# A change to a kernel

A Trainium2 kernel in raw Bass. Each change is traced through the code before it is run; then its result is given, and at the end why.

## The inputs

From the reference program:

~~~python
kernel_name = 'mk_flamingo_gated_d4_seqx_r4_c07a69'
~~~

The reference program's inputs, by name, type and shape:

~~~text
x: float32 [32, 112, 256]
ctx_1024: float32 [32, 375, 256]
mask_BxS2_bk0: bool [32, 375]
mask_BxSxS2_fk0: float32 [32, 112, 375]
mask_BxS2_bf1: bool [32, 375]
mask_BxSxS2_ik1: int32 [32, 112, 375]
g_xattn: float32 [4]
g_ffn: float32 [4]
L0_xattn_Wq: float32 [256, 256]
L0_xattn_bq: float32 [256]
L0_xattn_Wk: float32 [256, 256]
L0_xattn_bk: float32 [256]
L0_xattn_Wo: float32 [256, 256]
L0_xattn_bo: float32 [256]
L0_ffn_Wr: float32 [256, 8]
L0_ffn_norm_w: float32 [8, 256]
L0_ffn_Wg: float32 [8, 256, 512]
L0_ffn_Wu: float32 [8, 256, 512]
L0_ffn_Wd: float32 [8, 512, 256]
L0_ffn_f_norm: float32 [256]
L0_ffn_fWg: float32 [256, 128]
L0_ffn_fWu: float32 [256, 128]
L0_ffn_fWd: float32 [128, 256]
L1_ffn_ew: float32 [6, 3]
L1_ffn_act_w: float32 [6]
L1_ffn_We: float32 [20, 256, 256]
L1_ffn_be: float32 [20, 256]
L1_ffn_Wq: float32 [6, 256, 256]
L1_ffn_Wk: float32 [6, 256, 256]
L1_ffn_Wv: float32 [6, 256, 256]
L1_ffn_Wo: float32 [6, 256, 256]
L1_ffn_ln_g: float32 [256]
L1_ffn_ln_b: float32 [256]
L2_xattn_Wq: float32 [256, 256]
L2_xattn_bq: float32 [256]
L2_xattn_Wk: float32 [256, 256]
L2_xattn_bk: float32 [256]
L2_xattn_Wv: float32 [256, 256]
L2_xattn_bv: float32 [256]
L2_xattn_Wo: float32 [256, 256]
L2_xattn_bo: float32 [256]
L2_ffn_ternary_weight: int32 [256, 256]
L2_ffn_bias: float32 [256]
L2_ffn_act_scale: float32 []
L3_xattn_gamma: float32 [256]
L3_xattn_beta: float32 [256]
L3_ffn_router_w: float32 [8, 256]
L3_ffn_router_b: float32 [8]
L3_ffn_expert_weights: float32 [8, 256, 256]
~~~

## The kernel

This version passes the check below. Parts that the changes do not touch are left out, as marked.

~~~python
import concourse.bass as bass
from concourse import mybir
from itertools import count as counter
F32 = mybir.dt.float32
U32 = mybir.dt.uint32
I32 = mybir.dt.int32
U8 = mybir.dt.uint8
ALU = mybir.AluOpType
ACT = mybir.ActivationFunctionType
AX = mybir.AxisListType
B, S, D, L = 32, 112, 256, 375
P = 128
# ... lines 13 to 25 left out
def sb(nc, name, shape, dtype):
    return nc.alloc_sbuf_tensor(f"{name}_{next(SERIAL)}", shape, dtype)
# ... lines 28 to 128 left out
def first_attention(k, m):
    nc = k.nc
    CT, XR, AHEAD, LAG = 4, 4, 10, 3
    with nc.cleanup_on_exit():
# ... lines 133 to 152 left out
        add = sb(nc, "add", [S, 2, L], F32)
# ... lines 154 to 163 left out
        names = ("stats_done mean_done eps_added rstd_done normed bias_added xn_transposed xn_t_copied q_done q_copied qbk_copied mask_copied masks_done "
                 "scores_done logits_done probs_done probs_transposed probs_t_copied att_done att_copied out_done inv_done gain_done residual_done")
        s = {n: sem(nc, n) for n in names.split()}
        ctx_loaded = [sem(nc, f"ctx{j}_loaded") for j in range(NB)]
        with nc.Block() as block:
            @block.sync
            def _(sp):
# ... lines 171 to 175 left out
                for j in range(CT, B):
                    sp.wait_ge(s["scores_done"], j - CT + 1)
# ... lines 178 to 194 left out
            def _(pool):
                def norm_scale(g):
                    cut = slice(g * GROUP, (g + 1) * GROUP)
                    pool.wait_ge(s["mean_done"], (g + 1) * GROUP)
                    pool.tensor_scalar(var_eps[:, cut], mean_var[:, cut, 1], LN_EPS, None, ALU.add).then_inc(s["eps_added"], 1)
                    pool.wait_ge(s["eps_added"], g + 1)
                    pool.tensor_tensor(rstd[:, cut], var_eps[:, cut], k.neg_half[0:S, 0:GROUP], ALU.pow).then_inc(s["rstd_done"], 1)
# ... lines 202 to 212 left out
                def add_bias(j):
                    x = batch(k.x_sb, j)
                    pool.wait_ge(s["normed"], j + 1)
# ... lines 216 to 236 left out
            def _(dve):
                def statistics(j):
# ... lines 239 to 242 left out
                    dve.bn_stats(stats[:, j, :], batch(k.x_sb, j)).then_inc(s["stats_done"], 1)
                    dve.wait_ge(s["stats_done"], j + 1)
                    dve.bn_aggr(mean_var[:, j, :], stats[:, j, :]).then_inc(s["mean_done"], 1)
                def norm(j):
                    dve.wait_ge(s["rstd_done"], j // GROUP + 1)
                    dve.wait_ge(s["mean_done"], j + 1)
                    if j >= XR:
                        dve.wait_ge(s["xn_transposed"], j - XR + 1)
                    dve.tensor_scalar(xn[:, j % XR, :], batch(k.x_sb, j), mean_var[:, j, 0:1], rstd[:, j:j + 1], ALU.subtract, ALU.mult).then_inc(s["normed"], 1)
# ... lines 252 to 254 left out
                def mask_scores(j):
                    u, v = j % 2, j % LAG
                    dve.wait_ge(s["scores_done"], j + 1)
# ... lines 258 to 260 left out
                    dve.tensor_tensor_reduce(out=probs[:, v, :], in0=k.ps[0:S, SCORE + u, 0:L], in1=add[:, u, :], scale=1.0, scalar=BIG,
# ... lines 262 to 274 left out
                def out_statistics(j):
                    dve.wait_ge(s["residual_done"], j + 1)
                    dve.bn_stats(m.stats[:, j, :], batch(k.x_sb, j)).then_inc(m.s["stats_done"], 1)
                def out_mean(j):
                    dve.wait_ge(m.s["stats_done"], j + 1)
                    dve.bn_aggr(m.mean_var[:, j, :], m.stats[:, j, :]).then_inc(m.s["mean_done"], 1)
# ... lines 281 to 319 left out
            def _(act):
                def copy_xn(j):
                    u = j % 2
                    act.wait_ge(s["xn_transposed"], j + 1)
                    if j >= 2:
                        act.wait_ge(s["q_done"], j - 1)
                    act.activation(xn_t[:, u, :, :], k.ps[:, XNT, 0:DC * S].rearrange("p (c q) -> p c q", c=DC), ACT.Copy).then_inc(s["xn_t_copied"], 1)
                def copy_q(j):
                    u = j % 2
                    act.wait_ge(s["q_done"], j + 1)
                    if j >= 2:
                        act.wait_ge(s["scores_done"], j - 1)
                    for a in range(DC):
                        ins = act.activation(q_t[:, u, a, :], k.ps[:, Q, a * S:(a + 1) * S], ACT.Identity, bias=w.c0[:, a:a + 1])
                    ins.then_inc(s["q_copied"], 1)
                def exp(j):
                    v = j % LAG
                    act.wait_ge(s["logits_done"], j + 1)
                    act.activation(probs[:, v, :], probs[:, v, :], ACT.Exp, bias=neg_top[:, v:v + 1], scale=-1.0,
# ... lines 339 to 359 left out
                for j in range(B + LAG):
# ... lines 361 to 372 left out
                    if j == 20:
                        act.wait_ge(m.s["shared_loaded"], 80)
                        for c in range(DC):
                            act.activation(m.fwu[:, c, :], m.fwu[:, c, :], ACT.Copy, scale=m.f_norm[:, c:c + 1])
            @block.tensor
            def _(pe):
                def transpose_xn(j):
                    pe.wait_ge(s["normed"], j + 1)
                    if j:
                        pe.wait_ge(s["xn_t_copied"], j)
                    for c in range(DC):
                        mm = pe.transpose(k.ps[:, XNT, c * S:(c + 1) * S], xn[:, j % XR, c * P:(c + 1) * P], k.ident[0:S, 0:S])
                    mm.then_inc(s["xn_transposed"], 1)
                def project_q(j):
                    u = j % 2
                    pe.wait_ge(s["xn_t_copied"], j + 1)
# ... lines 389 to 397 left out
                def scores(j):
# ... lines 399 to 405 left out
                    mm.then_inc(s["scores_done"], 1)
# ... lines 407 to 452 left out
def masked_attention(k):
    nc = k.nc
    layer = 3
    SCALE = D ** -0.5
    MASKED = 9e15
    CT, MR, LAG, XR, AHEAD = 4, 3, 3, 4, 10
    mask_dram = k.inputs["mask_BxSxS2_ik1"]
    with nc.cleanup_on_exit():
        mask_in = sb(nc, "mask_in", [S, MR, 2, L], I32)
# ... lines 462 to 470 left out
        add = sb(nc, "add", [S, 2, L], F32)
# ... lines 472 to 485 left out
        names = ("rows_loaded rows_scaled stats_done mean_done eps_added rstd_done normed xn_transposed xn_t_copied scores_done masked_ready sized add_done "
                 "kept_done logits_done probs_done probs_transposed probs_t_copied att_done gain_done residual_done "
# ... lines 488 to 491 left out
        mask_loaded = [sem(nc, f"mask{j}_loaded") for j in range(MR)]
        with nc.Block() as block:
            @block.sync
            def _(sp):
                def load_masks(q):
                    if q >= MR:
                        sp.wait_ge(s["sized"], 2 * (q - MR + 1))
                    sp.dma_start(mask_in[:, q % MR, :, :], mask_dram[q, :, 0:2 * L].rearrange("s (u l) -> s u l", u=2)).then_inc(mask_loaded[q % MR], 16)
                def load_ctx_t(j):
                    if j >= CT:
                        sp.wait_ge(s["scores_done"], j - CT + 1)
# ... lines 503 to 510 left out
            def _(pool):
                def norm_scale(g):
                    cut = slice(g * GROUP, (g + 1) * GROUP)
                    pool.wait_ge(s["mean_done"], (g + 1) * GROUP)
                    pool.tensor_scalar(var_eps[:, cut], mean_var[:, cut, 1], LN_EPS, None, ALU.add).then_inc(s["eps_added"], 1)
                    pool.wait_ge(s["eps_added"], g + 1)
                    pool.tensor_tensor(rstd[:, cut], var_eps[:, cut], k.neg_half[0:S, 0:GROUP], ALU.pow).then_inc(s["rstd_done"], 1)
                def add_beta(j):
# ... lines 519 to 521 left out
                    pool.wait_ge(s["normed"], j + 1)
# ... lines 523 to 543 left out
            def _(dve):
                def statistics(j):
                    dve.bn_stats(stats[:, j, :], batch(k.x_sb, j)).then_inc(s["stats_done"], 1)
                    dve.wait_ge(s["stats_done"], j + 1)
                    dve.bn_aggr(mean_var[:, j, :], stats[:, j, :]).then_inc(s["mean_done"], 1)
                def norm(j):
                    dve.wait_ge(s["rstd_done"], j // GROUP + 1)
                    dve.wait_ge(s["mean_done"], j + 1)
                    if j >= XR:
                        dve.wait_ge(s["xn_transposed"], j - XR + 1)
                    dve.tensor_scalar(xn[:, j % XR, :], batch(k.x_sb, j), mean_var[:, j, 0:1], rstd[:, j:j + 1], ALU.subtract, ALU.mult).then_inc(s["normed"], 1)
                def mask_scores(j):
                    u, v = j % 2, j % LAG
                    dve.wait_ge(s["scores_done"], j + 1)
                    dve.wait_ge(s["add_done"], j + 1)
                    if j >= 2:
                        dve.wait_ge(s["logits_done"], j - 1)
                    dve.scalar_tensor_tensor(kept[:, u, :], add[:, u, :], 0.0, k.ps[0:S, SCORE + u, 0:L], ALU.is_equal, ALU.mult).then_inc(s["kept_done"], 1)
                    dve.wait_ge(s["kept_done"], j + 1)
                    if j >= LAG:
                        dve.wait_ge(s["probs_transposed"], j - LAG + 1)
                    dve.tensor_tensor_reduce(out=probs[:, v, :], in0=kept[:, u, :], in1=add[:, u, :], scale=1.0, scalar=BIG,
# ... lines 566 to 607 left out
            def _(act):
                def add_mask(j):
                    u = j % 2
                    act.wait_ge(mask_loaded[j // 2 % MR], 16 * (j // 2 // MR + 1))
                    act.activation(size[:, u, :], mask_in[:, j // 2 % MR, u, :], ACT.Abs).then_inc(s["sized"], 1)
# ... lines 613 to 615 left out
                    act.activation(add[:, u, :], size[:, u, :], ACT.Relu, bias=masked[:, :], scale=-MASKED).then_inc(s["add_done"], 1)
                def copy_xn(j):
                    u = j % 2
                    act.wait_ge(s["xn_transposed"], j + 1)
                    if j >= 2:
                        act.wait_ge(s["scores_done"], j - 1)
                    act.activation(xn_t[:, u, :, :], k.ps[:, XNT + u, 0:DC * S].rearrange("p (c q) -> p c q", c=DC), ACT.Copy,
                                   scale=-SCALE).then_inc(s["xn_t_copied"], 1)
                def exp(j):
                    v = j % LAG
                    act.wait_ge(s["logits_done"], j + 1)
                    act.activation(probs[:, v, :], probs[:, v, :], ACT.Exp, bias=neg_top[:, v:v + 1], scale=-1.0,
# ... lines 628 to 654 left out
            def _(pe):
                def transpose_xn(j):
                    u = j % 2
                    pe.wait_ge(s["normed"], j + 1)
                    if j >= 2:
                        pe.wait_ge(s["xn_t_copied"], j - 1)
                    for c in range(DC):
                        mm = pe.transpose(k.ps[:, XNT + u, c * S:(c + 1) * S], xn[:, j % XR, c * P:(c + 1) * P], k.ident[0:S, 0:S])
                    mm.then_inc(s["xn_transposed"], 1)
                def scores(j):
                    u = j % 2
                    pe.wait_ge(s["xn_t_copied"], j + 1)
                    pe.wait_ge(ctx_t_loaded[j % CT], 16 * (j // CT + 1))
                    if j >= 2:
                        pe.wait_ge(s["kept_done"], j - 1)
                    for c in range(DC):
                        mm = pe.matmul(k.ps[0:S, SCORE + u, 0:L], xn_t[:, u, c, :], ctx_t[:, j % CT, c, :], start=c == 0, stop=c == DC - 1)
                    mm.then_inc(s["scores_done"], 1)
# ... lines 673 to 710 left out
def mixture_weights(k, w):
# ... lines 712 to 733 left out
    names = "shared_loaded norms_loaded iota_ready tables_done gate_scaled up_scaled stats_done mean_done scale_step xr_scales_done r_invs_done"
    w.s = {n: sem(nc, n) for n in names.split()}
def token_scales(k, w, pool, g, part):
# ... lines 737 to 739 left out
    if part == 0:
        pool.wait_ge(s["mean_done"], (g + 1) * G)
# ... lines 742 to 752 left out
def route_tokens(k, w):
# ... lines 754 to 756 left out
    with nc.cleanup_on_exit():
# ... lines 758 to 784 left out
        names = ("normed transposed xt_copied logits_done logits_read exps_done best_found routes_done places_done places_read dve_step put_ready "
                 "gate_done gated_done up_done hidden_done down_done self_added added")
        s = {n: sem(nc, n) for n in names.split()}
        scattered = [sem(nc, f"scattered{g}") for g in range(GROUPS)]
        with nc.Block() as block:
# ... lines 790 to 809 left out
            def _(dve):
# ... lines 811 to 817 left out
                def normalise(g):
# ... lines 819 to 823 left out
                    for j in range(G):
                        x = g * G + j
                        dve.tensor_scalar(xr[:, g % 2, j, :], k.x_sb[:, x, :], w.mean_var[:, x, 0:1], w.xr_scale[:, x:x + 1],
                                          ALU.subtract, ALU.mult).then_inc(s["normed"], 1)
# ... lines 828 to 858 left out
                def find_rows(g):
                    dve.wait_ge(s["places_done"], g + 1)
                    place_ps = k.ps[0:S, PLACES, 0:G * E].rearrange("p (g e) -> p g e", g=G)
                    dve.tensor_scalar(late[:, :, :], place_ps, float(CAPACITY), None, ALU.is_ge)
# ... lines 863 to 894 left out
                def add_shared(g):
                    for j in range(G):
# ... lines 897 to 901 left out
                        dve.scalar_tensor_tensor(x, k.ps[0:S, DOWN + pair % 2, u * D:(u + 1) * D], shared_coef[:, j:j + 1], x,
                                                 ALU.mult, ALU.add).then_inc(s["added"], 1)
# ... lines 904 to 940 left out
            def _(pe):
                def transpose(g):
                    for q in range(4):
# ... lines 944 to 947 left out
                        for i in range(HJ):
                            if c == 0:
                                pe.wait_ge(s["normed"], G * g + h * HJ + i + 1)
# ... lines 951 to 981 left out
                def down(g):
                    for p in range(G // 2):
                        n = G // 2 * g + p
                        pe.wait_ge(s["hidden_done"], GH * g + 2 * p // HJ + 1)
                        if n >= 2:
                            pe.wait_ge(s["added"], 2 * (n - 1))
# ... lines 988 to 1002 left out
def run_experts(k, w):
# ... lines 1004 to 1006 left out
    with nc.cleanup_on_exit():
# ... lines 1008 to 1017 left out
        with nc.Block() as block:
# ... lines 1019 to 1031 left out
            def _(act):
                def copy_rows(u):
# ... lines 1034 to 1038 left out
                    for c in range(DC):
                        ins = act.activation(rows_t[:, u % 2, c, :], k.ps[:, RT + c, :], ACT.Copy, scale=w.norm[:, u // UNITS_E, c:c + 1])
# ... lines 1041 to 1052 left out
                    if u >= 2:
                        dve.wait_ge(rows_out[u - 2], 16)
                    for b in range(2):
                        dve.wait_ge(s["down_done"], 2 * u + b + 1)
                        dve.tensor_copy(out[:, u % 2, 2 * b:2 * b + 2, :], k.ps[:, DOWN + b, :].rearrange("p (t d) -> p t d", t=2)).then_inc(s["out_copied"], 1)
                for n in range(N * FC):
                    u, f = divmod(n, FC)
                    dve.wait_ge(s["gated_done"], n + 1)
                    dve.wait_ge(s["up_done"], n + 1)
                    if u >= 2 and f == 0:
                        dve.wait_ge(s["down_done"], 2 * (u - 1))
                    dve.tensor_tensor(hidden[:, u % 2, f, :], gated[:, n % 2, :], k.ps[:, UP + n % 2, :], ALU.mult).then_inc(s["hidden_done"], 1)
                    if f == 1 and u:
                        copy_out(u - 1)
                copy_out(N - 1)
            @block.tensor
            def _(pe):
                def transpose(u):
                    pe.wait_ge(rows_in[u], 16)
                    if u:
                        pe.wait_ge(s["rows_copied"], u)
                    for c in range(DC):
                        for t in range(TILES):
                            mm = pe.transpose(k.ps[:, RT + c, t * P:(t + 1) * P], rows[:, u % 2, t, c * P:(c + 1) * P], k.ident[:, :])
                    mm.then_inc(s["transposed"], 1)
                def down(u):
                    for t in range(TILES):
                        if t % 2 == 0 and u:
                            pe.wait_ge(s["out_copied"], 2 * (u - 1) + t // 2 + 1)
                        for f in range(FC):
                            if t == 0:
                                pe.wait_ge(s["hidden_done"], u * FC + f + 1)
                            mm = pe.matmul(k.ps[:, DOWN + t // 2, t % 2 * D:(t % 2 + 1) * D], hidden[:, u % 2, f, t * P:(t + 1) * P],
                                           w.wd[:, u // UNITS_E, f, :], start=f == 0, stop=f == FC - 1)
                        if t % 2:
                            mm.then_inc(s["down_done"], 1)
                transpose(0)
                for n in range(N * FC):
                    u, f = divmod(n, FC)
                    e = u // UNITS_E
                    if f == 0:
                        pe.wait_ge(w.expert_loaded[e], 48)
                        pe.wait_ge(s["rows_copied"], u + 1)
                    if n >= 2:
                        pe.wait_ge(s["gated_done"], n - 1)
                    for c in range(DC):
                        mm = pe.matmul(k.ps[:, GATE + n % 2, :], w.wg[:, e, c, f * P:(f + 1) * P], rows_t[:, u % 2, c, :], start=c == 0, stop=c == DC - 1)
                    mm.then_inc(s["gate_done"], 1)
                    if n >= 2:
                        pe.wait_ge(s["hidden_done"], n - 1)
                    for c in range(DC):
                        mm = pe.matmul(k.ps[:, UP + n % 2, :], w.wu[:, e, c, f * P:(f + 1) * P], rows_t[:, u % 2, c, :], start=c == 0, stop=c == DC - 1)
                    mm.then_inc(s["up_done"], 1)
                    if f == 0 and u:
                        down(u - 1)
                    if f == 1 and u + 1 < N:
                        transpose(u + 1)
                down(N - 1)
# ... lines 1111 to 1116 stand in the diff
    group_of = [g for g, (j0, j1) in enumerate(GROUPS) for _ in range(j0, j1)]
    mask_dram = k.inputs["mask_BxSxS2_fk0"]
    with nc.cleanup_on_exit():
        mask_in = sb(nc, "mask_in", [S, MR, 2, L], F32)
# ... lines 1121 to 1126 stand in the diff
        rstd = sb(nc, "rstd", [S, B], F32)
        xn = sb(nc, "xn", [S, XR, D], F32)
        xn_t = sb(nc, "xn_t", [P, 2, DC, S], F32)
        keep = sb(nc, "keep", [S, 2, L], F32)
        add = sb(nc, "add", [S, 2, L], F32)
        kept = sb(nc, "kept", [S, 2, L], F32)
        probs = sb(nc, "probs", [S, LAG, L], F32)
        neg_top = sb(nc, "neg_top", [S, LAG], F32)
        row_sum = sb(nc, "row_sum", [S, B], F32)
# ... lines 1136 to 1142 stand in the diff
        ctx_loaded = [sem(nc, f"ctx{j}_loaded") for j in range(NB)]
        ctx_t_loaded = [sem(nc, f"ctx_t{j}_loaded") for j in range(CT)]
        mask_loaded = [sem(nc, f"mask{j}_loaded") for j in range(MR)]
        with nc.Block() as block:
            @block.sync
# ... lines 1148 to 1154 stand in the diff
                    if j >= CT:
                        sp.wait_ge(s["scores_done"], j - CT + 1)
                    sp.dma_start(ctx_t[:, j % CT, :, :], k.ctx_t_dram[j]).then_inc(ctx_t_loaded[j % CT], 16)
                def load_ctx(j):
                    sp.wait_ge(s["att_done"], j - NB + 1)
                    sp.dma_start(k.ctx_sb[:, j % NB, :, :], k.inputs["ctx_1024"][j % B]).then_inc(ctx_loaded[j % NB], 16)
                for j in range(B + NB):
                    if j % 2 == 0 and j < B:
                        load_masks(j // 2)
                    if j < B:
                        load_ctx_t(j)
                    if j >= NB:
                        load_ctx(j)
                for j in range(NB):
                    sp.wait_ge(ctx_loaded[j], 16 * (B // NB))
            @block.gpsimd
            def _(pool):
                def fetch(j):
                    if j >= FR:
                        pool.wait_ge(s["added"], TOP_K * (j - FR + 1))
                    for r in range(TOP_K):
                        pool.indirect_dma_start(fetched[:, j % FR, r, :], None, k.outputs[:, :],
                                                bass.IndirectOffsetOnAxis(ap=w.fetch_at[:, r, j:j + 1], axis=0)).then_inc(fetch_loaded[j % FR], 16)
                def norm_scale(g):
                    j0, j1 = GROUPS[g]
                    cut = slice(j0, j1)
                    pool.wait_ge(s["mean_done"], j1)
# ... lines 1182 to 1199 stand in the diff
                norm_scale(2)
# ... lines 1201 to 1208 stand in the diff
                        fetch(j + FETCH_LEAD)
            @block.vector
            def _(dve):
                def add_fetched(j):
                    x = batch(k.x_sb, j)
                    dve.wait_ge(fetch_loaded[j % FR], 16 * TOP_K * (j // FR + 1))
                    for r in range(TOP_K):
                        if r:
                            dve.wait_ge(s["added"], TOP_K * j + r)
                        dve.scalar_tensor_tensor(x, fetched[:, j % FR, r, :], w.coef[:, r, j:j + 1], x, ALU.mult, ALU.add).then_inc(s["added"], 1)
                def statistics(j):
                    dve.wait_ge(s["added"], TOP_K * (j + 1))
                    dve.bn_stats(stats[:, j, :], batch(k.x_sb, j)).then_inc(s["stats_done"], 1)
                    dve.wait_ge(s["stats_done"], j + 1)
                    dve.bn_aggr(mean_var[:, j, :], stats[:, j, :]).then_inc(s["mean_done"], 1)
                def norm(j):
                    dve.wait_ge(s["rstd_done"], group_of[j] + 1)
                    dve.wait_ge(s["mean_done"], j + 1)
                    if j >= XR:
                        dve.wait_ge(s["xn_transposed"], j - XR + 1)
                    dve.tensor_scalar(xn[:, j % XR, :], batch(k.x_sb, j), mean_var[:, j, 0:1], rstd[:, j:j + 1], ALU.subtract, ALU.mult).then_inc(s["normed"], 1)
                def mask_scores(j):
                    u, v = j % 2, j % LAG
                    dve.wait_ge(s["scores_done"], j + 1)
                    dve.wait_ge(s["keep_done"], j + 1)
                    if j >= 2:
                        dve.wait_ge(s["logits_done"], j - 1)
                    dve.scalar_tensor_tensor(kept[:, u, :], k.ps[0:S, SCORE + u, 0:L], -1.0, keep[:, u, :], ALU.add, ALU.mult).then_inc(s["kept_done"], 1)
                    dve.wait_ge(s["kept_done"], j + 1)
                    dve.wait_ge(s["add_done"], j + 1)
                    if j >= LAG:
                        dve.wait_ge(s["probs_transposed"], j - LAG + 1)
                    dve.tensor_tensor_reduce(out=probs[:, v, :], in0=kept[:, u, :], in1=add[:, u, :], scale=1.0, scalar=BIG,
                                             op0=ALU.add, op1=ALU.min, accum_out=neg_top[:, v:v + 1]).then_inc(s["logits_done"], 1)
                def row_gain(j):
                    cut = slice(j, j + 1)
                    dve.wait_ge(s["probs_done"], j + 1)
                    dve.tensor_scalar(row_sum[:, cut], row_sum[:, cut], 1e-30, None, ALU.max).then_inc(s["sum_cut"], 1)
                    dve.wait_ge(s["sum_cut"], j + 1)
                    dve.reciprocal(gain[:, cut], row_sum[:, cut]).then_inc(s["gain_done"], 1)
                def residual(j):
                    x = batch(k.x_sb, j)
# ... lines 1251 to 1257 stand in the diff
                    if j == 1:
                        norm(0)
                for j in range(1, XR):
                    norm(j)
                for j in range(4, ADD_LEAD):
                    add_fetched(j)
                    statistics(j)
                for j in range(B + LAG + 1):
                    if j < B:
                        mask_scores(j)
                    if 0 <= j - LAG + 1 < B:
                        row_gain(j - LAG + 1)
                    if 0 <= j - LAG < B:
                        residual(j - LAG)
                    if j + XR < B:
                        norm(j + XR)
                    if j + ADD_LEAD < B:
                        add_fetched(j + ADD_LEAD)
                        statistics(j + ADD_LEAD)
            @block.scalar
            def _(act):
                def add_mask(j):
                    u = j % 2
                    act.wait_ge(mask_loaded[j // 2 % MR], 16 * (j // 2 // MR + 1))
# ... lines 1282 to 1287 stand in the diff
                    if j >= 2:
                        act.wait_ge(s["scores_done"], j - 1)
                    act.activation(xn_t[:, u, :, :], k.ps[:, XNT + u, 0:DC * S].rearrange("p (c q) -> p c q", c=DC), ACT.Copy,
                                   scale=-SCALE).then_inc(s["xn_t_copied"], 1)
                def exp(j):
                    v = j % LAG
                    act.wait_ge(s["logits_done"], j + 1)
                    act.activation(probs[:, v, :], probs[:, v, :], ACT.Exp, bias=neg_top[:, v:v + 1], scale=-1.0,
                                   accum_out=row_sum[:, j:j + 1]).then_inc(s["probs_done"], 1)
                def copy_probs_t(j):
                    u = j % 2
                    act.wait_ge(s["probs_transposed"], j + 1)
                    if j >= 2:
# ... lines 1301 to 1308 stand in the diff
                        copy_xn(j + 1)
                    if 0 <= j - 2 < B:
# ... lines 1311 to 1316 stand in the diff
            def _(pe):
                def transpose_xn(j):
                    u = j % 2
                    pe.wait_ge(s["normed"], j + 1)
                    if j >= 2:
                        pe.wait_ge(s["xn_t_copied"], j - 1)
                    for c in range(DC):
                        mm = pe.transpose(k.ps[:, XNT + u, c * S:(c + 1) * S], xn[:, j % XR, c * P:(c + 1) * P], k.ident[0:S, 0:S])
                    mm.then_inc(s["xn_transposed"], 1)
                def scores(j):
                    u = j % 2
                    pe.wait_ge(s["xn_t_copied"], j + 1)
                    pe.wait_ge(ctx_t_loaded[j % CT], 16 * (j // CT + 1))
                    if j >= 2:
                        pe.wait_ge(s["kept_done"], j - 1)
                    for c in range(DC):
                        mm = pe.matmul(k.ps[0:S, SCORE + u, 0:L], xn_t[:, u, c, :], ctx_t[:, j % CT, c, :], start=c == 0, stop=c == DC - 1)
                    mm.then_inc(s["scores_done"], 1)
                def transpose_probs(j):
                    u = j % 2
                    pe.wait_ge(s["probs_done"], j + 1)
                    if j >= 2:
                        pe.wait_ge(s["probs_t_copied"], j - 1)
                    for r in range(KC):
                        mm = pe.transpose(k.ps[0:KR, PT + u, r * S:(r + 1) * S], probs[:, j % LAG, r:L:KC], k.ident[0:S, 0:S])
                    mm.then_inc(s["probs_transposed"], 1)
                def attend(j):
                    u = j % 2
                    if j >= NB:
                        pe.wait_ge(ctx_loaded[j % NB], 16 * (j // NB))
                    pe.wait_ge(s["probs_t_copied"], j + 1)
                    if j >= 2:
                        pe.wait_ge(s["residual_done"], j - 1)
                    for r in range(KC):
                        mm = pe.matmul(k.ps[0:S, OUT + u, 0:D], probs_t[:, u, r, :], k.ctx_sb[0:KR, j % NB, r, :], start=r == 0, stop=r == KC - 1)
                    mm.then_inc(s["att_done"], 1)
                transpose_xn(0)
                for j in range(B + LAG):
                    if j + 1 < B:
                        transpose_xn(j + 1)
                    if 0 <= j - 2 < B:
                        transpose_probs(j - 2)
                    if j < B:
                        scores(j)
                    if 0 <= j - 2 < B:
                        attend(j - 2)
def mixture_of_experts(k, w):
    nc = k.nc
    with nc.cleanup_on_exit():
        w.wg = sb(nc, "wg", [P, E, DC, F], F32)
        w.wu = sb(nc, "wu", [P, E, DC, F], F32)
        w.wd = sb(nc, "wd", [P, E, FC, D], F32)
        w.expert_loaded = [sem(nc, f"expert{e}_loaded") for e in range(E)]
        route_tokens(k, w)
        run_experts(k, w)
NODES, HEADS, HD = 6, 8, D // 8
EDGES = 20
PAIR = 2
# ... lines 1375 to 1387 left out
def searched_weights(k, w):
# ... lines 1389 to 1391 left out
    with nc.cleanup_on_exit():
# ... lines 1393 to 1412 left out
        with nc.Block() as block:
# ... lines 1414 to 1424 left out
            def _(act):
# ... lines 1426 to 1431 left out
                for c in range(NODES):
                    act.wait_ge(node_loaded[c], 112)
                    act.activation(w.wq[:, c, :, :], we[:, c % RING, 0, :, :], ACT.Copy, scale=ew[:, 3 * c:3 * c + 1])
                    act.activation(w.wo[:, c, :, :], w.wo[:, c, :, :], ACT.Copy, scale=act_w[:, c:c + 1]).then_inc(wo_scaled, 1)
# ... lines 1436 to 1507 left out
def searched_network(k):
    nc = k.nc
    edges = searched_edges()
    with nc.cleanup_on_exit():
# ... lines 1512 to 1561 left out
        names = ("stats_done mean_done eps_added rstd_done normed in_stats_done in_mean_done in_eps_added in_rstd_done in_normed "
                 "input_transposed input_copied qh_done kh_done v_done qh_copied kh_copied v_copied scores_done top_done diff_done "
# ... lines 1564 to 1566 left out
        with nc.Block() as block:
            @block.gpsimd
            def _(pool):
# ... lines 1570 to 1601 left out
                pool.wait_ge(s["mean_done"], NB)
                pool.tensor_scalar(var_eps[:, :], mean_var[:, :, 1], LN_EPS, None, ALU.add).then_inc(s["eps_added"], 1)
                pool.wait_ge(s["eps_added"], 1)
                pool.tensor_tensor(rstd[:, :], var_eps[:, :], k.neg_half[0:S, 0:NB], ALU.pow).then_inc(s["rstd_done"], 1)
# ... lines 1606 to 1611 left out
            def _(dve):
                for j in range(NB):
                    dve.bn_stats(stats[:, j, :], batch(k.x_sb, j)).then_inc(s["stats_done"], 1)
                for j in range(NB):
                    dve.wait_ge(s["stats_done"], j + 1)
                    dve.bn_aggr(mean_var[:, j, :], stats[:, j, :]).then_inc(s["mean_done"], 1)
                dve.wait_ge(s["mean_done"], NB)
                dve.wait_ge(s["rstd_done"], 1)
                for j in range(NB):
                    dve.tensor_scalar(first_input(j // PAIR)[:, j % PAIR, :], batch(k.x_sb, j), mean_var[:, j, 0:1], rstd[:, j:j + 1],
                                      ALU.subtract, ALU.mult).then_inc(s["normed"], 1)
# ... lines 1623 to 1627 left out
                def subtract_top(m):
                    scores = k.ps[0:S, SCORE:SCORE + 4, 0:PAIR * HQ * S].rearrange("p r (g t) -> p r g t", t=S)
                    dve.wait_ge(s["scores_done"], m + 1)
# ... lines 1631 to 1680 left out
            def _(act):
# ... lines 1682 to 1691 left out
                def with_bias(out, bank, bias, c):
                    for a in range(DC):
                        ins = act.activation(out[:, a, :], k.ps[:, bank, a * PS:(a + 1) * PS], ACT.Identity, bias=bias[:, c, a:a + 1])
                    return ins
                def copy_qk(m):
                    c = place(m)[1]
                    act.wait_ge(s["kh_done"], m + 1)
                    if m:
                        act.wait_ge(s["scores_done"], m)
# ... lines 1701 to 1719 left out
                def exp(m):
                    act.wait_ge(s["diff_done"], m + 1)
                    act.activation(probs[:, m % 2, :, :, :], probs[:, m % 2, :, :, :], ACT.Exp, scale=HD ** -0.5).then_inc(s["probs_done"], 1)
# ... lines 1723 to 1741 left out
            def _(pe):
                def transpose_input(g):
                    if g < STREAMS:
                        pe.wait_ge(s["normed"], PAIR * (g + 1))
# ... lines 1746 to 1811 left out
                def scores(m):
# ... lines 1813 to 1825 left out
                    mm.then_inc(s["scores_done"], 1)
# ... lines 1827 to 1941 left out
def many_headed_attention(k):
    nc = k.nc
    with nc.cleanup_on_exit():
# ... lines 1945 to 1965 left out
        add = sb(nc, "add", [S, 2, L], F32)
# ... lines 1967 to 1976 left out
        names = ("stats_done mean_done eps_added rstd_done normed bias_added mask_copied masks_done xn_transposed xn_t_copied q_done q_masked "
                 "k_done k_copied v01_done v01_copied v2_done v2_copied scores_done logits_done probs_done head_transposed even_copied odd_copied "
                 " att_done raw_copied raw_transposed inv_done att_normed att_transposed att_t_copied out_done residual_done")
        s = {n: sem(nc, n) for n in names.split()}
        with nc.Block() as block:
# ... lines 1982 to 1987 left out
            def _(pool):
                pool.wait_ge(w.pad_loaded, 16)
                for j in range(B):
                    u = j % 2
                    x = batch(k.x_sb, j)
                    pool.wait_ge(s["mean_done"], j + 1)
                    pool.tensor_scalar(var_eps[:, u:u + 1], mean_var[:, u, 1:2], LN_EPS, None, ALU.add).then_inc(s["eps_added"], 1)
                    pool.wait_ge(s["eps_added"], j + 1)
                    pool.tensor_tensor(rstd[:, u:u + 1], var_eps[:, u:u + 1], k.neg_half[0:S, 0:1], ALU.pow).then_inc(s["rstd_done"], 1)
                    pool.wait_ge(s["rstd_done"], j + 1)
                    if j >= 2:
                        pool.wait_ge(s["xn_transposed"], j - 1)
                    pool.tensor_scalar(xn[:, u, :], x, mean_var[:, u, 0:1], rstd[:, u:u + 1], ALU.subtract, ALU.mult).then_inc(s["normed"], 1)
# ... lines 2001 to 2007 left out
            def _(dve):
                def statistics(j):
                    if j >= 2:
                        dve.wait_ge(s["normed"], j - 1)
                    dve.bn_stats(stats[:, j % 2, :], batch(k.x_sb, j)).then_inc(s["stats_done"], 1)
                    dve.wait_ge(s["stats_done"], j + 1)
                    dve.bn_aggr(mean_var[:, j % 2, :], stats[:, j % 2, :]).then_inc(s["mean_done"], 1)
# ... lines 2015 to 2020 left out
                def mask_scores(n):
                    j, u = n // UNITS, n % 3
                    dve.wait_ge(s["scores_done"], n + 1)
# ... lines 2024 to 2026 left out
                    for h in range(UNIT):
                        dve.tensor_tensor_reduce(out=probs[:, u, h, :], in0=k.ps[0:S, SCORE + h, 0:L], in1=add[:, j % 2, :], scale=1.0, scalar=BIG,
# ... lines 2029 to 2073 left out
            def _(act):
                def exp(n, half):
                    u = n % 3
                    for h in range(2 * half, 2 * half + 2):
                        act.wait_ge(s["logits_done"], UNIT * n + h + 1)
                        act.activation(probs[:, u, h, :], probs[:, u, h, :], ACT.Exp, bias=neg_top[:, u, h:h + 1], scale=-1.0).then_inc(s["probs_done"], 1)
# ... lines 2080 to 2084 left out
                def copy_xn(j):
                    act.wait_ge(s["xn_transposed"], j + 1)
                    act.activation(xn_t[:, :, :], k.ps[:, SMALL, D:D + DC * S].rearrange("p (a t) -> p a t", a=DC), ACT.Copy).then_inc(s["xn_t_copied"], 1)
                def copy_k(j, a):
                    act.wait_ge(s["k_done"], DC * j + a + 1)
                    act.activation(k_t[:, j % 2, a, :], k.ps[:, SMALL, 0:L], ACT.Identity, bias=w.bk[:, a:a + 1]).then_inc(s["k_copied"], 1)
# ... lines 2091 to 2095 left out
                def copy_v2(j):
                    act.wait_ge(s["v2_done"], j + 1)
                    if j + 1 < B:
                        act.wait_ge(s["xn_transposed"], j + 2)
# ... lines 2100 to 2131 left out
            def _(pe):
                def scores(n):
# ... lines 2134 to 2142 left out
                    mm.then_inc(s["scores_done"], 1)
# ... lines 2144 to 2179 left out
                def transpose_xn(j):
                    pe.wait_ge(s["normed"], j + 1)
                    for a in range(DC):
                        mm = pe.transpose(k.ps[:, SMALL, D + a * S:D + (a + 1) * S], xn[:, j % 2, a * P:(a + 1) * P], k.ident[0:S, 0:S])
                    mm.then_inc(s["xn_transposed"], 1)
                def project_k(j, a):
                    if a == 0:
                        pe.wait_ge(w.ctx_t_loaded[j % 2], 16 * (j // 2 + 1))
                        pe.wait_ge(s["xn_t_copied"], j + 1)
# ... lines 2189 to 2254 left out
def ternary_layer(k):
    nc = k.nc
    PAIRS = B // 2
    AHEAD = 6
    GROUPS = ((0, 2), (2, 6), (6, 11), (11, 16))
    XT, OUT, OUTS, W = 0, 2, 4, 7
    with nc.cleanup_on_exit():
        names = ("weights_loaded rows_loaded shifted scale_cut inverted weights_transposed weights_copied stats_done mean_done eps_added "
                 "rstd_done scales_done shifts_done normed clipped rounded transposed copied masked guarded out_done residual_done")
# ... lines 2264 to 2267 left out
        bias = sb(nc, "bias", [1, 2 * D], F32)
        scale = sb(nc, "scale", [P, 1], F32)
# ... lines 2270 to 2281 left out
        with nc.Block() as block:
            @block.sync
            def _(sp):
                sp.dma_start(ternary_i[:, :, :], k.inputs["L2_ffn_ternary_weight"]).then_inc(s["weights_loaded"], 16)
                sp.dma_start(scale[:, :], row(k.inputs["L2_ffn_act_scale"]).partition_broadcast(P)).then_inc(s["rows_loaded"], 16)
                for u in range(2):
                    sp.dma_start(bias[:, u * D:(u + 1) * D], row(k.inputs["L2_ffn_bias"])).then_inc(s["rows_loaded"], 16)
            @block.gpsimd
            def _(pool):
                for g, (p0, p1) in enumerate(GROUPS):
                    cut = slice(2 * p0, 2 * p1)
                    pool.wait_ge(s["mean_done"], 2 * p1)
                    pool.tensor_scalar(var_eps[:, cut], mean_var[:, cut, 1], LN_EPS, None, ALU.add).then_inc(s["eps_added"], 1)
                    pool.wait_ge(s["eps_added"], g + 1)
                    pool.tensor_tensor(rstd[:, cut], var_eps[:, cut], k.neg_half[0:S, 0:2 * (p1 - p0)], ALU.pow).then_inc(s["rstd_done"], 1)
                    pool.wait_ge(s["rstd_done"], g + 1)
# ... lines 2298 to 2305 left out
            def _(act):
                def normalise(p):
# ... lines 2308 to 2310 left out
                    for u in range(2):
                        j = 2 * p + u
                        ins = act.activation(normal[:, p % 4, u, :], k.x_sb[:, j, :], ACT.Identity, bias=shift[:, j:j + 1], scale=gain[:, j:j + 1])
                    ins.then_inc(s["normed"], 1)
                def copy(p):
# ... lines 2316 to 2318 left out
                    act.activation(steps_t[:, p % 3, :], k.ps[:, XT + p % 2, 0:2 * DC * S], ACT.Copy, scale=scale[:, :]).then_inc(s["copied"], 1)
                pipeline(PAIRS, [(normalise, 0), (copy, 2)])
            @block.vector
            def _(dve):
                def statistics(p):
                    for j in (2 * p, 2 * p + 1):
                        dve.bn_stats(stats[:, j, :], k.x_sb[:, j, :]).then_inc(s["stats_done"], 1)
                def means(p):
                    for j in (2 * p, 2 * p + 1):
                        dve.wait_ge(s["stats_done"], j + 1)
                        dve.bn_aggr(mean_var[:, j, :], stats[:, j, :]).then_inc(s["mean_done"], 1)
                def clip(p):
                    t = normal[:, p % 4, :, :]
                    dve.wait_ge(s["normed"], p + 1)
# ... lines 2333 to 2356 left out
                dve.tensor_scalar(scale[:, :], scale[:, :], 1e-5, None, ALU.max).then_inc(s["scale_cut"], 1)
                dve.wait_ge(s["scale_cut"], 1)
                dve.reciprocal(inv_scale[:, :], scale[:, :]).then_inc(s["inverted"], 1)
# ... lines 2360 to 2383 left out
            def _(pe):
# ... lines 2385 to 2398 left out
                def add_bias(p):
# ... lines 2400 to 2403 left out
                    pe.matmul(k.ps[0:S, OUT + p % OUTS, :], k.ones[0:1, 0:S], bias[:, :], start=True, stop=False)
# ... lines 2405 to 2416 left out
def routed_layer(k):
    nc = k.nc
    with nc.cleanup_on_exit():
# ... lines 2420 to 2476 left out
        names = ("stats_done mean_done eps_added rstd_done normed transposed xt_copied logits_done exps_ready exps_done dve_step "
                 "best_found weights_done experts_done added")
        s = {n: sem(nc, n) for n in names.split()}
        with nc.Block() as block:
            @block.sync
            def _(sp):
                for j in range(0, B, 2):
                    sp.wait_ge(s["added"], E3 * (j + 2))
                    sp.dma_start(k.out[j:j + 2].rearrange("b s d -> s b d"), k.x_sb[:, j:j + 2, :]).then_inc(k.stored, 16)
            @block.gpsimd
            def _(pool):
                for g in range(HALVES):
                    cut = slice(g * BODY, (g + 1) * BODY)
                    pool.wait_ge(s["mean_done"], BODY * (g + 1))
                    pool.tensor_scalar(var_eps[:, cut], mean_var[:, cut, 1], LN_EPS, None, ALU.add).then_inc(s["eps_added"], 1)
                    pool.wait_ge(s["eps_added"], g + 1)
                    pool.tensor_tensor(rstd[:, cut], var_eps[:, cut], k.neg_half[0:S, 0:BODY], ALU.pow).then_inc(s["rstd_done"], 1)
            @block.vector
            def _(dve):
# ... lines 2496 to 2502 left out
                def statistics(j):
                    dve.bn_stats(stats[:, j, :], batch(k.x_sb, j)).then_inc(s["stats_done"], 1)
                    if j:
                        dve.wait_ge(s["stats_done"], j)
                        dve.bn_aggr(mean_var[:, j - 1, :], stats[:, j - 1, :]).then_inc(s["mean_done"], 1)
                def last_mean(j):
                    dve.wait_ge(s["stats_done"], j + 1)
                    dve.bn_aggr(mean_var[:, j, :], stats[:, j, :]).then_inc(s["mean_done"], 1)
                def norm(j):
                    dve.wait_ge(s["rstd_done"], j // BODY + 1)
                    dve.wait_ge(s["mean_done"], j + 1)
                    if j >= 2:
                        dve.wait_ge(s["transposed"], j - 1)
                    dve.tensor_scalar(xn[:, j % 2, :], batch(k.x_sb, j), mean_var[:, j, 0:1], rstd[:, j:j + 1], ALU.subtract, ALU.mult).then_inc(s["normed"], 1)
# ... lines 2517 to 2550 left out
                def scale(g):
# ... lines 2552 to 2559 left out
                def add_experts(j):
                    for e in range(0, E3, TWO):
                        for t in range(TWO):
                            for u in range(2):
# ... lines 2564 to 2567 left out
                                if n >= 2:
                                    dve.wait_ge(s["added"], n - 1)
                                at = (j // 2 * (E3 // TWO) + e // TWO) * 2 + u
                                dve.scalar_tensor_tensor(x, k.ps[0:S, Y + at % YB, t * D:(t + 1) * D], weight[:, j + u, e + t:e + t + 1], x,
                                                         ALU.mult, ALU.add).then_inc(s["added"], 1)
# ... lines 2573 to 2583 left out
                scale(0)
                dve.wait_ge(s["weights_done"], 1)
                for j in range(0, BODY, 2):
                    add_experts(j)
                    if j < 4:
                        for i in range(BODY + 4 * j, BODY + 4 * j + 8):
                            dve.bn_stats(stats[:, i, :], batch(k.x_sb, i)).then_inc(s["stats_done"], 1)
                        for i in range(BODY + 4 * j, BODY + 4 * j + 8):
                            dve.wait_ge(s["stats_done"], i + 1)
                            dve.bn_aggr(mean_var[:, i, :], stats[:, i, :]).then_inc(s["mean_done"], 1)
# ... lines 2594 to 2605 left out
                    elif j == 14:
                        scale(1)
# ... lines 2608 to 2620 left out
            def _(pe):
                def transpose(j):
                    pe.wait_ge(s["normed"], j + 1)
# ... lines 2624 to 2636 left out
                def experts(j):
                    for e in range(0, E3, TWO):
                        for u in range(2):
                            at = (j // 2 * (E3 // TWO) + e // TWO) * 2 + u
                            if at >= YB:
                                before = at - YB
                                pair, w = divmod(before, E3)
                                pe.wait_ge(s["added"], pair * E3 * 2 + (w // 2 * TWO + TWO - 1) * 2 + w % 2 + 1)
# ... lines 2645 to 2665 left out
def build(nc, k):
    k.nc = nc
    with nc.cleanup_on_exit(), nc.allow_non_contiguous_dma(reason="bias vectors as columns"):
# ... lines 2669 to 2750 left out
~~~

## The check

Each version is built for the chip and then run in the instruction-level simulator with its race detector on. The run must end, and the outputs must be finite and agree with the reference within bounds. A version can fail by a data race, a semaphore race, a deadlock, NaN or inf, wrong values, a read of memory that it has not written, or a refusal by the build. The simulator fills memory that was never written with NaN and refuses most reads of bytes that still belong to an earlier tile.

## Change 1, to the kernel above

~~~diff
--- before.py
+++ after.py
@@ -1111,6 +1111,7 @@
 def gathered_attention(k, w):
     nc = k.nc
     SCALE = D ** -0.5
+    STEEP = 1e30
     CT, MR, LAG, XR, FR = 4, 3, 3, 4, 5
     ADD_LEAD, FETCH_LEAD = 9, 12
     GROUPS = ((0, 1), (1, 4)) + tuple((j, j + 4) for j in range(4, B, 4))
@@ -1121,6 +1122,7 @@
         ctx_t = sb(nc, "ctx_t", [P, CT, DC, L], F32)
         fetched = sb(nc, "fetched", [S, FR, TOP_K, D], F32)
         minus_one = sb(nc, "minus_one", [S, 1], F32)
+        one = sb(nc, "one", [S, 1], F32)
         stats = sb(nc, "stats", [S, B, 6], F32)
         mean_var = sb(nc, "mean_var", [S, B, 2], F32)
         var_eps = sb(nc, "var_eps", [S, B], F32)
@@ -1136,7 +1138,7 @@
         probs_t = sb(nc, "probs_t", [KR, 2, KC, S], F32)
         gain = sb(nc, "gain", [S, B], F32)
         XNT, SCORE, PT, OUT = 0, 2, 4, 6
-        names = ("one_ready added stats_done mean_done eps_added rstd_done normed xn_transposed xn_t_copied scores_done keep_done add_done "
+        names = ("ones_ready added stats_done mean_done eps_added rstd_done normed xn_transposed xn_t_copied scores_done keep_done add_done "
                  "kept_done logits_done probs_done probs_transposed probs_t_copied att_done sum_cut gain_done residual_done")
         s = {n: sem(nc, n) for n in names.split()}
         fetch_loaded = [sem(nc, f"fetch{j}_loaded") for j in range(FR)]
@@ -1148,7 +1150,6 @@
             def _(sp):
                 def load_masks(q):
                     if q >= MR:
-                        sp.wait_ge(s["keep_done"], 2 * (q - MR + 1))
                         sp.wait_ge(s["add_done"], 2 * (q - MR + 1))
                     sp.dma_start(mask_in[:, q % MR, :, :], mask_dram[q, :, 0:2 * L].rearrange("s (u l) -> s u l", u=2)).then_inc(mask_loaded[q % MR], 16)
                 def load_ctx_t(j):
@@ -1182,18 +1183,11 @@
                     pool.tensor_scalar(var_eps[:, cut], mean_var[:, cut, 1], LN_EPS, None, ALU.add).then_inc(s["eps_added"], 1)
                     pool.wait_ge(s["eps_added"], g + 1)
                     pool.tensor_tensor(rstd[:, cut], var_eps[:, cut], k.neg_half[0:S, 0:j1 - j0], ALU.pow).then_inc(s["rstd_done"], 1)
-                def keep_mask(j):
-                    u = j % 2
-                    pool.wait_ge(mask_loaded[j // 2 % MR], 16 * (j // 2 // MR + 1))
-                    if j >= 2:
-                        pool.wait_ge(s["kept_done"], j - 1)
-                    pool.tensor_scalar(keep[:, u, :], mask_in[:, j // 2 % MR, u, :], -1.0, None, ALU.is_ge).then_inc(s["keep_done"], 1)
                 fetch(0)
                 fetch(1)
                 norm_scale(0)
                 fetch(2)
                 fetch(3)
-                keep_mask(0)
                 norm_scale(1)
                 for j in range(4, 8):
                     fetch(j)
@@ -1201,8 +1195,6 @@
                 for j in range(8, FETCH_LEAD):
                     fetch(j)
                 for j in range(B):
-                    if j + 1 < B:
-                        keep_mask(j + 1)
                     if j % 4 == 3 and j + 5 < B:
                         norm_scale(group_of[j + 5])
                     if j + FETCH_LEAD < B:
@@ -1251,7 +1243,8 @@
                     dve.wait_ge(s["gain_done"], j + 1)
                     dve.wait_ge(s["att_done"], j + 1)
                     dve.scalar_tensor_tensor(x, k.ps[0:S, OUT + j % 2, 0:D], gain[:, j:j + 1], x, ALU.mult, ALU.add).then_inc(s["residual_done"], 1)
-                dve.memset(minus_one[:, :], -1.0).then_inc(s["one_ready"], 1)
+                dve.memset(minus_one[:, :], -1.0).then_inc(s["ones_ready"], 1)
+                dve.memset(one[:, :], 1.0).then_inc(s["ones_ready"], 1)
                 for j in range(4):
                     add_fetched(j)
                     statistics(j)
@@ -1282,6 +1275,12 @@
                     if j >= 2:
                         act.wait_ge(s["logits_done"], j - 1)
                     act.activation(add[:, u, :], mask_in[:, j // 2 % MR, u, :], ACT.Relu, bias=minus_one[:, :], scale=-1.0).then_inc(s["add_done"], 1)
+                def keep_mask(j):
+                    u = j % 2
+                    act.wait_ge(s["add_done"], j + 1)
+                    if j >= 2:
+                        act.wait_ge(s["kept_done"], j - 1)
+                    act.activation(keep[:, u, :], add[:, u, :], ACT.Relu, bias=one[:, :], scale=-STEEP).then_inc(s["keep_done"], 1)
                 def copy_xn(j):
                     u = j % 2
                     act.wait_ge(s["xn_transposed"], j + 1)
@@ -1301,8 +1300,9 @@
                         act.wait_ge(s["att_done"], j - 1)
                     act.activation(probs_t[:, u, :, :], k.ps[0:KR, PT + u, 0:KC * S].rearrange("p (c q) -> p c q", c=KC), ACT.Copy,
                                    scale=k.tg[0:KR, 1:2]).then_inc(s["probs_t_copied"], 1)
-                act.wait_ge(s["one_ready"], 1)
+                act.wait_ge(s["ones_ready"], 2)
                 add_mask(0)
+                keep_mask(0)
                 copy_xn(0)
                 for j in range(B + LAG):
                     if j + 1 < B:
@@ -1311,6 +1311,7 @@
                         copy_probs_t(j - 2)
                     if j + 1 < B:
                         add_mask(j + 1)
+                        keep_mask(j + 1)
                     if j < B:
                         exp(j)
             @block.tensor
~~~

### Trace

1. The diff, hunk by hunk.
- A constant `STEEP = 1e30`.
- A new SBUF tensor `one` [S, 1] F32, 4 bytes per partition.
- `one_ready` is renamed `ones_ready`.
- `load_masks` on SP loses its wait on `keep_done`, while the `add_done` wait stays. The buffer is `mask_in`, MR = 3 slots.
- Pool loses the definition of `keep_mask`, with its waits on `mask_loaded` and `kept_done`, plus the calls `keep_mask(0)` and `keep_mask(j + 1)`.
- DVE renames its increment and adds `memset(one, 1.0)` with a second increment.
- ACT gains `keep_mask(j)`, which reads `add[:, u]`, writes `keep[:, u]` and increments `keep_done`.
- ACT waits for `ones_ready` 2, calls `keep_mask(0)` after `add_mask(0)`, and calls `keep_mask(j + 1)` after `add_mask(j + 1)`.

2. Names and constants. The only uses of the old name in this function were the memset and the ACT wait, and both are changed. The two DVE memsets each add 1, so the total is 2. `act.wait_ge(s["ones_ready"], 2)` can be met only when both have completed. `minus_one` and `one` are therefore written before any ACT bias read. The new tensor's own data is 4 bytes per partition and the full space total cannot be formed.

3. Operand legality. `act.activation(keep, add, ACT.Relu, bias=one[:, :], scale=-STEEP)` has fp32 SBUF operands and a [112, 1] bias over 112 partitions. 1e30 is representable in fp32. The shapes are [112, 375] on both sides. `add_mask` has the same operand form.

4. Are the values equal? The old keep was 1.0 where mask >= -1, otherwise 0.0. `add_mask` gives add = max(0, -mask - 1), so add is exactly 0 when mask >= -1 and positive otherwise.
- With add = 0: relu(-0 + 1) = 1.
- With mask just under -1: the fp32 step there is about 1.2e-7, so add is about 1.2e-7. The product is -1.2e23 and relu gives 0.
- No add between 0 and 1e-30 can arise from fp32 values near -1, so no fractional keep appears.

5. Can the steep scale make an inf or NaN? For add above about 3.4e8 the product passes -3.4e38 and becomes -inf inside the instruction. Adding 1 leaves -inf. The Trainium skill's ScalarE page says the affine is one fused multiply-add, and that infinities of its result go to per-function special results. It does not list the one for Relu, but mathematically it is 0. A NaN would need 0 times inf or inf minus inf. The scale is finite, the bias is 1, and add = 0 gives a plain 0. Nothing infinite is stored by this line. The mask's values are not printed, so a small doubt about how Relu treats -inf remains.

6. Read-after-write on ACT: `add_mask(j)` writes add and `keep_mask(j)` reads it on the same engine. The first line of `keep_mask` is `act.wait_ge(s["add_done"], j + 1)`. For j = 0 it needs 1, given by `add_mask(0)`. For j = 15 it needs 16, and for j = 31 it needs 32. Each is the completion of the write being read.

7. Can `add_mask(j)` overwrite add while `keep_mask(j - 2)` still reads it? `add_mask(2)` waits for `logits_done` >= 1. `logits_done` 1 comes from `mask_scores(0)`, whose earlier wait is `keep_done` >= 1, the completion of `keep_mask(0)`. The read has thus finished through DVE. At j = 31, `logits_done` >= 30 covers `mask_scores(29)`, which waited for `keep_done` >= 30. DVE's own read of add is covered by the same semaphore.

8. Reuse of keep: `keep_mask(2)` waits for `kept_done` >= 1, which is DVE finishing its read of `keep[:, 0]`. For j = 31 it waits for 30, meaning batch 29 in slot 1. The wait closes both the overwrite of a value being read and the double write. DVE waits for `keep_done` >= j + 1 before reading. Increments now come from a single engine, and each `keep_mask(j)` is tied behind `kept_done` of j - 2. Could `keep_mask(j)` and `keep_mask(j - 1)` finish out of order? The ScalarE queue is strict FIFO, and `add_mask(j)` stands between them. An order of completion is also forced by `logits_done` >= j - 1 up to batch j - 2. For the adjacent pair, both are increments of one engine running in order.

9. `mask_in` after the dropped wait. Its readers were Pool's `keep_mask` and ACT's `add_mask`. Now only `add_mask` reads it, because the new `keep_mask` reads add. `load_masks(3)` refills slot 0 after `add_done` >= 2, when batches 0 and 1 have been read. `load_masks(15)` also uses slot 0 and waits for `add_done` >= 26, which covers batches 24 and 25 of load 12. The remaining line covers every reader. `mask_loaded[0]` goes from 16 to 32 only after ACT has passed its wait for 16, since `add_done` implies that.

10. Did Pool's lost waits protect anything else? `fetch(j)` carries its own `added` wait for FR = 5 slots: `fetch(5)` needs TOP_K * 1. That also implies DVE has passed the `fetch_loaded` wait of the earlier round. `norm_scale(g)` waits for `mean_done` >= j1 and writes private columns. `w.fetch_at` is only read here. Pool may run earlier, but its accesses stay guarded.

11. Is there a cycle? ACT's prologue runs `add_mask(0)`, which needs the mask load and the memsets; those memsets are DVE's first instructions. Then come `keep_mask(0)` and `copy_xn(0)`. DVE's `mask_scores(0)` needs `keep_done` 1, already issued. At ACT trip j, `add_mask(j + 1)` needs `logits_done` >= j, and `keep_mask(j + 1)` needs `kept_done` >= j. Batch j - 1's kept increment precedes its logits increment, so the new wait adds no dependency. At trip 1 this is batch 0. At trip 30 it is batch 29, and DVE needed only `keep_done` 30, issued in trip 28. `keep_mask(j)` is issued in trip j - 1 before `exp(j - 1)`, and `mask_scores(j - 1)` does not depend on it. SP's `load_masks` waits only for `add_done`. On Pool, removing instructions removes dependencies. The last call is `keep_mask(31)` at trip 30, which gives `keep_done` 32, what `mask_scores(31)` asks for.

12. Weighing. No race, cycle or wrong value follows from the printed lines. The riskiest new access is ACT's read of add beside its reuse two batches later. It is closed by `dve.wait_ge(s["keep_done"], j + 1)` standing before the `logits_done` increment on which `add_mask` waits. The residual doubt is Relu of -inf for very large masks, with tight SBUF space a smaller one. The forecast is that the version should pass.

Verdict before the run: it passes the check (chance of passing: 88 in 100).

### Result

The version produced NaN or inf.

~~~text
NonfiniteError: dt.float32@add_255_set:[[750, 112], [1, 375]]_scaled_and_biased has 38528 nonfinite elements, 91.73333333333333%
~~~

## Trying a fix

Step 5 found the overflow. The message's `add_255` is `keep_mask`'s input; 38528 of its 112 × 375 = 42000 scaled elements (91.73%) are nonfinite before Relu matters. `STEEP = 1e30` set it off. A repair by the scale must lower it yet turn the smallest positive `add`, 2^-23, into at least 1.

~~~diff
--- before.py
+++ after.py
@@ -1112,5 +1112,5 @@
     nc = k.nc
     SCALE = D ** -0.5
-    STEEP = 1e30
+    STEEP = 8388608.0
     CT, MR, LAG, XR, FR = 4, 3, 3, 4, 5
     ADD_LEAD, FETCH_LEAD = 9, 12
~~~

With 2^23, `add` = 0 still gives 1, and the smallest positive `add`, 2^-23, gives exactly -1 + 1 = 0. The product stays finite up to an `add` of about 4e31. No instruction, count or byte changes, so the waits hold as traced. The open risk is that the mask's magnitude is not printed: a value near the fp32 limit would still overflow. Values such as 9e15 or 1e30 are safe. Chance of passing: 87 in 100.

The patched version passed the check.

The pass confirms that 2^23 keeps this mask's intermediates finite and its flags right; the patched version was not run on a chip. The patch cures the overflow by changing one constant, and adds no wait. It keeps the whole change and raises the largest `add` that stays finite from about 3.4e8 to about 4e31. The comparison that the change replaced formed no product and had no such limit. The similar `scale=-MASKED` in `masked_attention` acts on `size`, the ACT.Abs of an int32 mask, and stays finite, so it needs no mending.

## Why change 1 failed

The deciding rule is that the scaled and biased value must itself be finite in fp32, before Relu is applied. It comes from the simulator's message; the check's text lists NaN or inf as a failure but does not speak of intermediates.

Before the change, `pool.tensor_scalar` compared the mask with -1.0 by `ALU.is_ge`, so no large product was formed. The message comes from the simulator and does not show harm on a chip. By the Trainium skill's ScalarE page, an infinity after the affine goes to a per-function special result; if Relu's result for -inf is 0, a chip would still write the right flag.

The trace in hindsight. Step 5 reached the exact place and closed it wrongly. It dismissed the -inf with "Nothing infinite is stored by this line", as if only stored values counted. What Relu makes of -inf did not decide the run, since the check stopped at the value before Relu.

The mask's values are not printed, but the same file has `MASKED = 9e15` in `masked_attention`. A fill of that size here would give a product of 9e45, far past fp32. The trace never tried such a number.

Step 4 tested only the small end of `add`, near -1, and its result there holds; the large end was left to step 5. Step 12 repeated the doubt about Relu of -inf but ranked it as residual. The ordering, reuse and deadlock counts in steps 6 to 11 hold on recount, and the patched version keeps those lines unchanged.

To carry over. When a steep scale turns a value into a 0/1 flag through an activation, multiply it by the largest plausible operand as well as the smallest, and require the scaled and biased intermediate, not only the stored result, to stay finite in fp32.
